# A change to a kernel

A Trainium2 kernel in raw Bass. Each change is traced through the code before it is run; then its result is given, and at the end why.

## The inputs

From the reference program:

~~~python
kernel_name = 'mk_adj_resnorm_d2_adj_r2_edbdba'
_drawn_inputs = setup_inputs
def setup_inputs(seed: int=0):
    np.random.seed(seed)
    _w = jnp.asarray
    def _rec_inputs():
        import jax
        import jax.numpy as jnp
        _gk = jax.random.key(seed)
        x = -0.0005207 + 1.001 * jax.random.normal(jax.random.fold_in(_gk, 1), (8192, 128), jnp.float32)
        _a = jax.random.bernoulli(jax.random.fold_in(_gk, 2), 0.000488281, (8192, 8192))
        _a = jnp.logical_or(_a, jnp.swapaxes(_a, -1, -2))
        _a = jnp.logical_or(_a, jnp.eye(8192, dtype=bool))
        adj = _a.astype(jnp.int32)
        return (x, adj)
    x, adj = _rec_inputs()
    def _L0_gnn_setup():
        import jax, jax.numpy as jnp
        import numpy as np
        ALPHA = 0.2
        MASK_VAL = -9000000000000000.0
        key = jax.random.key(seed)
        k1, k2, k3, k4 = jax.random.split(key, 4)
        N, Fin, Fout = (4096, 128, 128)
        h = jax.random.normal(k1, (N, Fin), dtype=jnp.float32)
        adj = jax.random.randint(k2, (N, N), 0, 2, dtype=jnp.int32)
        W = jax.random.normal(k3, (Fin, Fout), dtype=jnp.float32) * 0.06
        a = jax.random.normal(k4, (2 * Fout, 1), dtype=jnp.float32) * 0.06
        return {'h': h, 'adj': adj, 'W': W, 'a': a}
    _L0_gnn_all = _L0_gnn_setup()
    _L0_gnn_in = {k: v for k, v in _L0_gnn_all.items() if k in ('W', 'a')}
    del _L0_gnn_all
    def _L1_gnn_setup():
        import jax, jax.numpy as jnp
        import numpy as np
        N = 8192
        F_IN = 128
        F_OUT = 128
        key = jax.random.key(seed)
        k1, k2, k3 = jax.random.split(key, 3)
        x = jax.random.normal(k1, (N, F_IN), dtype=jnp.float32)
        adj = jax.random.randint(k2, (N, N), 0, 2, dtype=jnp.int32)
        stdv = np.sqrt(6.0 / (2 * F_IN + F_OUT)).astype(np.float32)
        weight = jax.random.uniform(k3, (2 * F_IN, F_OUT), dtype=jnp.float32, minval=-stdv, maxval=stdv)
        bias = jnp.zeros((F_OUT,), dtype=jnp.float32)
        return {'x': x, 'adj': adj, 'weight': weight, 'bias': bias}
    _L1_gnn_all = _L1_gnn_setup()
    _L1_gnn_in = {k: v for k, v in _L1_gnn_all.items() if k in ('weight', 'bias')}
    del _L1_gnn_all
    return {'x': x, 'adj': adj, 'L0_gnn_W': _L0_gnn_in['W'], 'L0_gnn_a': _L0_gnn_in['a'], 'L1_gnn_weight': _L1_gnn_in['weight'], 'L1_gnn_bias': _L1_gnn_in['bias']}
def setup_inputs(seed=0):
    import zlib
    import numpy as np
    out = dict(_drawn_inputs(seed))
    spreads = {'L1_gnn_bias': (0.0, 0.1)}
    factors = {}
    for name, (base, spread) in spreads.items():
        noise = np.random.default_rng([zlib.crc32(name.encode()), seed]).standard_normal(out[name].shape)
        drawn = base * np.exp(spread * noise) if base else spread * noise
        out[name] = jnp.asarray(drawn.astype(out[name].dtype))
    for name, factor in factors.items():
        out[name] = (out[name] * factor).astype(out[name].dtype)
    return out
~~~

## The kernel

This version passes the check below. Parts that the changes do not touch are left out, as marked.

~~~python
from contextlib import ExitStack
import concourse.bass as bass
from concourse import mybir
ALU = mybir.AluOpType
ACT = mybir.ActivationFunctionType
AX = mybir.AxisListType
F32 = mybir.dt.float32
BF16 = mybir.dt.bfloat16
F16 = mybir.dt.float16
F8 = mybir.dt.float8e4
U16 = mybir.dt.uint16
U8 = mybir.dt.uint8
I32 = mybir.dt.int32
P = 128
BITS = 16
WPT = P // BITS
TPG = 2
# ... lines 18 to 22 left out
UNIT = 16
HALF = 8
MASK_SLOTS = 8
EDGE_SLOTS = 4
EDGES = 0x4040
BIG = 2.0 ** 88
X_SCALE = 2.0 ** 11
E_SCALE = 2.0 ** 14
# ... lines 31 to 36 left out
ALPHA = 0.2
def adj_resnorm_kernel(nc, x, adj, w0, a0, w1, b1, consts, out):
    N, F = x.shape
    NG = N // GROUP
    NJ = N // P
    UPG = NJ // UNIT
    FD = F + 1
    ROW = 2 * FD
    WIDE_ROW = ROW + 1
    PITCH = WIDE_ROW + (-WIDE_ROW) % 8
    PARTS = 2 * F
    XB = 4
    NX = NJ // XB
    COLS = UNIT * P
    WPU = UNIT * WPR
    NR = N // ROWS
    s_dram = nc.dram_tensor("s_and_t", [2 * NJ, P], F32, kind="Internal").ap()
# ... lines 54 to 57 left out
    with ctx:
        def sb(name, shape, dt):
            return ctx.enter_context(nc.sbuf_tensor(name, shape, dt))
        def sem(name):
            return ctx.enter_context(nc.semaphore(name))
        words = sb("words", [P, NG, NJ * WPR // PAIR], U16)
        factors = sb("factors", [P, 2, NJ, PITCH], F16)
        adj_space = sb("adj_space", [P, N], I32)
        edge_ring = sb("edge_ring", [P, EDGE_SLOTS, UNIT, P], U16)
        level_ring = sb("level_ring", [P, MASK_SLOTS, HALF, P], U16)
# ... lines 68 to 70 left out
        cols = sb("cols", [P, 12, NJ], F32)
        one = sb("one", [P, 24], F32)
        mean_row = sb("mean_row", [P, FD], F32)
        part_sums = sb("part_sums", [P, TPG, ROW], F32)
# ... lines 75 to 80 left out
        wh_top = sb("wh_top", [P, NX], F32)
        x_sums = sb("x_sums", [P, NX], F32)
        wide_flag = sb("wide_flag", [P, 1], I32)
        top_low = sb("top_low", [P, 4], F32)
        wide_one = sb("wide_one", [P, 8], F32)
        ident = consts_sb[:, 0:P]
        s_col, t_col, t_big, e_col, f_col, u_col, v_col, y_col, uy_col, vy_col, e_den, f_den = \
            (cols[:, k, :] for k in range(12))
        t_max, _, wh_max, wh_one, neg_t, neg_ft, inv_wh, scale_e, ones, sum_x = (one[:, k:k + 1] for k in range(10))
# ... lines 90 to 95 stand in the diff
        scaled = row_sums[:, :, FD:FD + F]
        exp_in = part_sums[:, :, 0:F]
        wh = words[:, NG // 2:, :].rearrange("p g w -> p (g w)").bitcast(F32)[:, 0:NJ * F]\
            .rearrange("p (j f) -> p j f", f=F)
        early = words[:, 2:NG // 2, :].rearrange("p g w -> p (g w)").bitcast(F32)
        sizes, at, early_of = dict(product=3 * UNIT * F, wq=F + 2, w_turn=P, a_sb=2,
                                   s_turn=P, sum_xb=P), 0, {}
        for name, size in sizes.items():
            early_of[name] = early[:, at:at + size]
            at += size
# ... lines 106 to 111 stand in the diff
        joined = adj_space[:, :].rearrange("p (s t c) -> p s t c", s=ADJ_SLOTS, t=TILES)
        row_words = words[:, :, :].rearrange("p (n q) w -> p n (q w)", q=PAIR)
        ring_1 = adj_space[:, :].bitcast(U16).rearrange("p (s j r) -> p s j r", s=RING_1, j=UNIT)
        ring_1_bytes = ring_1.bitcast(F8)
        late = edge_ring[:, 0, :, :].rearrange("p j r -> p (j r)").bitcast(F32)
# ... lines 117 to 126 left out
        consts_in, w0_in, a0_in, w1_in, bias_in = (sem(n) for n in "consts_in w0_in a0_in w1_in bias_in".split())
        x_in_sem = [sem(f"x_in{k}") for k in range(NX // 2 + 1)]
        adj_in = [sem(f"adj_in{c}") for c in range(ADJ_SLOTS)]
        s_row_in = [sem("s_row_in0"), sem("s_row_in1")]
        s_spread, s_row_ok, wh_copied = sem("s_spread"), sem("s_row_ok"), sem("wh_copied")
        rows_in, rows1_in = sem("rows_in"), [sem("rows1_in0"), sem("rows1_in1")]
        parts_in = [sem(f"parts_in{k}") for k in range(NJ // HALF)]
        s_out, x1_out, parts_out = (sem(n) for n in "s_out x1_out parts_out".split())
        y_out = [sem("y_out0"), sem("y_out1")]
        pack_w_ok, ones_ok, half_ok = (sem(n) for n in "pack_w_ok ones_ok half_ok".split())
        w0_turned, w_turn_ok, wa_made, wa_ok = (sem(n) for n in "w0_turned w_turn_ok wa_made wa_ok".split())
        x_turned, x_t_ok, wh_made, wh_ok, top_ok = (sem(n) for n in "x_turned x_t_ok wh_made wh_ok top_ok".split())
        s_turned, s_turn_ok, sum_x_ok, sum_xb_ok = (sem(n) for n in "s_turned s_turn_ok sum_x_ok sum_xb_ok".split())
# ... lines 140 to 151 stand in the diff
            sem(n) for n in "y_ok stats_ok mv_ok var_ok rstd_ok x1_ok high_part low_part".split())
        (low_ok, spread_ok, wide_ok, wh_saved, wh_out, w_t_in, w_wh_in, w_adj_in, w_x_in, w_stored, w_parts_in, w_step,
         w_max, w_exp, w_turned, w_copied, w_sum, w_hidden, w_elu_in, w_elu, w_y, w_stats, w_mv, w_var, w_rstd, w_x1, w_high,
         w_low, w_masks) = (sem(n) for n in (
            "low_ok spread_ok wide_ok wh_saved wh_out w_t_in w_wh_in w_adj_in w_x_in w_stored w_parts_in w_step "
            "w_max w_exp w_turned w_copied w_sum w_hidden w_elu_in w_elu w_y w_stats w_mv w_var w_rstd w_x1 w_high "
            "w_low w_masks").split())
# ... lines 159 to 164 stand in the diff
        x_tiles = x.rearrange("(j p) f -> p j f", p=P)
        adj_tiles = adj.rearrange("(n t p) c -> n p t c", n=NR, t=TILES)
        out_rows = out.rearrange("(g b p) f -> g p b f", g=NG, p=P)
        x_rows = x.rearrange("(g b p) f -> g p b f", g=NG, p=P)
        x1_blocks = x1_dram.rearrange("(n b p) f -> n p b f", n=NR, p=P)
# ... lines 170 to 172 left out
        s_rows = s_dram[0:NJ, :].rearrange("(g j) p -> g (j p)", g=NG)
        t_row_dram = s_dram[NJ:2 * NJ, :].rearrange("j p -> (j p)")
        adj_rows = adj.rearrange("(i p) c -> i p c", p=P)
        x_tile, x1_tile, parts_tile = (d.rearrange("(i p) f -> i p f", p=P) for d in (x, x1_dram, parts_dram))
        wide_f32 = factors[:, :, :, :].rearrange("p k j r -> p (k j r)").bitcast(F32)
        t_all = wide_f32[:, 0:N]
        wh_all = wide_f32[:, N:N + NJ * F].rearrange("p (j f) -> p j f", f=F)
        adj_all = adj_space[:, :]
        adj_01 = adj_all.bitcast(F32)
        prob = [r[:, :, :, :].rearrange("p a j r -> p (a j r)").bitcast(F32) for r in (edge_ring, level_ring)]
        prob_t = [s_row[:, :, :].rearrange("p k r -> p (k r)"),
                  part_sums[:, :, :].rearrange("p b r -> p (b r)")[:, 0:4 * P]]
        HC = N // 2
        edge_bytes = edge_ring[:, :, :, :].bitcast(F8)
# ... lines 187 to 194 left out
        def _(sp):
# ... lines 196 to 209 left out
            for k in range(NX // 2 + 1):
                first, end = max(2 * k - 1, 0), min(2 * k + 1, NX)
                sp.dma_start(x_in[:, first:end].rearrange("p k j f -> p (k j) f"),
                             x_tiles[:, XB * first:XB * end, :]).then_inc(x_in_sem[k], 16)
# ... lines 214 to 218 left out
            with sp.If(wide > 0):
                sp.dma_start(wh_dram.rearrange("(j p) f -> p j f", p=P), wh).then_inc(wh_out, 16)
                sp.wait_ge(wh_out, 16)
            sp.sem_inc(wh_saved, 1)
# ... lines 223 to 235 left out
            GPH = HALF // TPG
            for k in range(NJ // HALF):
                sp.wait_ge(mask_used, 8 * (NG - 1) + k + 1 + MASK_SLOTS)
                if k == NJ // HALF - 2:
                    load_x(NG - 1)
                    store_x1(NG - 2)
                if k == NJ // HALF - 1:
                    store_x1(NG - 1)
                sp.wait_ge(parts_out, 16 * GPH * (k + 1))
                sp.dma_start(factors[:, 0, HALF * k:HALF * (k + 1), 0:PARTS], parts_tiles[:, HALF * k:HALF * (k + 1), :])\
# ... lines 246 to 252 left out
            with sp.If(wide > 0):
                for k in range(NJ // HALF):
                    sp.wait_ge(parts_in[k], 16)
                sp.wait_ge(mask1_ok, UPG)
                sp.sem_inc(w_max, 1)
                sp.sem_inc(w_y, 1)
                sp.sem_inc(w_stored, 32)
                sp.dma_start(t_all, t_row_dram.partition_broadcast(P)).then_inc(w_t_in, 16)
                sp.dma_start(wh_all, wh_dram.rearrange("(j p) f -> p j f", p=P)).then_inc(w_wh_in, 16)
                with sp.Fori(0, NJ) as i:
# ... lines 263 to 267 left out
                sp.wait_ge(w_stored, 32 * (NJ + 1))
                sp.dma_start(factors[:, 0, :, 0:PARTS], parts_tiles).then_inc(w_parts_in, 16)
# ... lines 270 to 291 left out
        def _(pool):
            def load_adj(n, c, first=False):
                if not first:
                    pool.wait_ge(packed, UPG * (n - 1) + c + 1)
                    pool.sem_inc(adj_free, 1)
                pool.dma_start(adj_ring[:, c, :, :], adj_tiles[n, :, :, c * COLS:(c + 1) * COLS]).then_inc(adj_in[c], 16)
            pool.memset(minus_half, -0.5).then_inc(half_ok, 1)
            pool.wait_ge(x_in_sem[NX // 2 - 3], 16)
# ... lines 300 to 305 left out
            pool.partition_all_reduce(wh_max, wh_one, P, bass.bass_isa.ReduceOp.max).then_inc(wh_max_ok, 1)
# ... lines 307 to 325 left out
            with pool.If(is_wide(pool) > 0):
                with pool.Fori(TPG, TPG * NJ + 1, TPG) as n:
# ... lines 328 to 331 left out
        def _(act):
            act.wait_ge(w0_turned, 1)
            act.activation(w_turn, turn_ps[0][:, 0:P], ACT.Copy).then_inc(w_turn_ok, 1)
            act.wait_ge(wa_made, 1)
            act.activation(wq[:, F:F + 2], turn_ps[1][:, 0:2], ACT.Copy).then_inc(wa_ok, 1)
            def copy_turned(k):
# ... lines 338 to 340 left out
                act.activation(x_t[:, k % 2, :], turn_ps[k % 2][:, :], ACT.Copy, accum_out=x_sums[:, k:k + 1])\
                    .then_inc(x_t_ok, 1)
            def copy_words(n, c):
                act.wait_ge(packed, UPG * n + c + 1)
                act.activation(row_words[:, n, c * WPU:(c + 1) * WPU], pack_ps[c % 2][:, 0:WPU], ACT.Copy)\
                    .then_inc(words_ok, 1)
            def copy_wh(k):
                act.wait_ge(wh_ok, k + 1)
                act.activation(wh[:, XB * k:XB * (k + 1), :].rearrange("p (h j) f -> p h j f", h=2),
                               wh_banks(k)[:, :, :, 0:F], ACT.Copy).then_inc(wh_copied, 1)
            def first_scores(j0, j1):
                for j in range(j0, j1):
                    if j % UNIT == 0:
                        act.wait_ge(t_big_ok, j // UNIT + 1)
                    a = act.activation(level_bytes[:, j // HALF, j % HALF, :], s_row[:, 0, :], ACT.Relu,
# ... lines 356 to 361 stand in the diff
                    act.wait_ge(s_spread, 1)
                    act.activation(s_row[:, :, :].rearrange("p k r -> p (k r)"), pack_ps[1][:, :], ACT.Copy)\
# ... lines 364 to 377 stand in the diff
                act.sem_inc(slot_free, 1)
                for j in range(HALF):
                    a = act.activation(level_bytes[:, h % MASK_SLOTS, j, :], s_row[:, slot, :], ACT.Relu,
                                       bias=t_big[:, h * HALF + j:h * HALF + j + 1], scale=-BIG,
                                       saturate=False)
                a.then_inc(score_ok, 1)
            def exponential(g):
                act.wait_ge(exp_in_ok, g + 1)
                act.activation(exp_in, exp_in, ACT.Exp).then_inc(exp_ok, 1)
            def high_parts(g, first=False):
# ... lines 388 to 390 left out
                act.activation(parts[:, :, 0:F], rows_y[:, :, :], ACT.Copy, scale=X_SCALE).then_inc(high_part, 1)
            def group(g, slot, loads, next_words, before_last=None, second=False):
                if not second:
                    act.wait_ge(s_row_in[slot], 16 * loads)
                for h in range(8):
                    if h or not second:
                        scores(g, slot, h)
                    if second and h == UPG + 1:
                        act.wait_ge(wh_saved, 1)
                        act.wait_ge(e_low_ok, UPG + 1)
                        act.wait_ge(f_low_ok, UPG + 1)
                    if h == UPG and not second:
                        high_parts(g - 2, before_last)
                    if h % 2 and h // 2 in next_words:
                        copy_words(*next_words[h // 2])
# ... lines 406 to 434 stand in the diff
            with act.Fori(2, NR - 1) as n:
                group(PAIR * n, 0, n, {1: (n, 3), 3: (n + 1, 0)})
                group(PAIR * n + 1, 1, n, {1: (n + 1, 1), 3: (n + 1, 2)})
            group(NG - 2, 0, NR - 1, {1: (NR - 1, 3)})
# ... lines 439 to 442 left out
            with act.If(is_wide(act) > 0):
                with act.Fori(0, NJ) as i:
                    act.wait_ge(w_max, i + 2)
                    for k in range(2):
                        act.activation(prob[k], prob[k], ACT.Exp, bias=neg_max, accum_out=half_sum[:, k:k + 1])\
                            .then_inc(w_exp, 1)
                    for q in range(NX):
                        act.wait_ge(w_turned, NX * i + q + 1)
                        act.wait_ge(w_sum, NX * i + q + 1)
                        act.activation(prob_t[q % 2], turn_ps[q % 2][:, :], ACT.Copy).then_inc(w_copied, 1)
                    act.wait_ge(w_elu_in, i + 1)
                    act.activation(mean_row[:, 0:F], mean_row[:, 0:F], ACT.Exp).then_inc(w_elu, 1)
                    act.wait_ge(w_x1, i + 1)
                    act.activation(parts[:, 0, 0:F], rows_y[:, 0, :], ACT.Copy, scale=X_SCALE).then_inc(w_high, 1)
            def copy_turned_1(n, first=False):
# ... lines 458 to 460 left out
                act.activation(x1_turned, turn_ps[0][:, :], ACT.Copy).then_inc(turned1_ok, 1)
            def copy_sums(n, slot, first=False):
# ... lines 463 to 465 left out
                for q in range(PAIR):
                    cs = slice(q * GROUP, (q + 1) * GROUP)
                    act.activation(sums_turned[:, cs], pack_ps[slot][:, cs], ACT.Copy).then_inc(sum_copied, 1)
            def copy_last_sums():
                act.wait_ge(proj1_ok, PAIR * (NR - 1))
                for q in range(PAIR):
                    cs = slice(q * GROUP, (q + 1) * GROUP)
                    act.wait_ge(mask1_used, UPG * NR + RING_1 + q)
                    act.activation(sums_turned[:, cs], pack_ps[1 - q][:, cs], ACT.Copy).then_inc(sum_copied, 1)
# ... lines 475 to 486 left out
        def _(pe):
            pe.sem_inc(mask_used, MASK_SLOTS)
            pe.sem_inc(mask1_used, RING_1)
# ... lines 490 to 497 left out
            def turn_x(k):
# ... lines 499 to 502 left out
                for j in range(XB):
                    m = pe.transpose(turn_ps[k % 2][:, j * P:(j + 1) * P], x_in[:, k, j, :], ident)
                m.then_inc(x_turned, 1)
            def make_wh(k):
                pe.wait_ge(x_t_ok, k + 1)
                if k >= 2:
                    pe.wait_ge(wh_copied, k - 1)
                for j in range(XB):
# ... lines 511 to 519 left out
            def pack_bits(c):
# ... lines 521 to 525 left out
                for j in range(UNIT):
# ... lines 527 to 531 left out
            def spread_s():
                pe.wait_ge(wh_ok, 1)
                for j in range(2 * TPG):
                    m = pe.matmul(pack_ps[1][:, j * P:(j + 1) * P], s_col[:, j:j + 1].to_broadcast([P, P]), ident,
# ... lines 536 to 538 left out
            for k in range(NX):
                if k + 1 < NX:
                    turn_x(k + 1)
                make_wh(k)
                if k == 2:
                    spread_s()
            pe.wait_ge(wh_ok, NX)
            pe.transpose(turn_ps[0][:, 0:P], cols[:, 0:2, :].rearrange("p k j -> p (k j)"), ident).then_inc(s_turned, 1)
            pe.wait_ge(pack_w_ok, 2 * TILES - 1)
# ... lines 548 to 561 stand in the diff
                            edge_bytes[:, (h // 2) % EDGE_SLOTS, (h % 2) * HALF + j, b * P:(b + 1) * P]
                        m = pe.matmul(acc[a][:, 0:WIDE_ROW], mask, factors[:, neg, jj, 0:WIDE_ROW],
                                      start=(jj == 0), stop=(jj == NJ - 1))
                        if h == 7 and a < 2 * TPG - 1 and j == HALF - 1:
                            m.then_inc(acc_done, 1)
                        if a == 2 * TPG - 1 and j == HALF - 1:
                            m.then_inc(mask_used, 1)
                        if pack_chunk is not None and j % 2:
                            w = pack_tile(pack_chunk, (a * HALF + j) // 2)
                if pack_chunk is not None:
                    w.then_inc(packed, 1)
            def group(g, packs):
                for c in range(UPG):
                    for h in (2 * c, 2 * c + 1):
                        n, pack_chunk = packs.get(c, (0, None)) if h % 2 else (0, None)
                        if pack_chunk is not None:
                            packable(n, pack_chunk)
                        multiply(g, h, pack_chunk=pack_chunk)
            pe.wait_ge(wh_copied, NX)
# ... lines 581 to 584 left out
            pe.wait_ge(den_hi_ok, 4)
# ... lines 586 to 599 left out
            with pe.If(wide > 0):
                pe.sem_inc(w_sum, 2)
                pe.wait_ge(low_part, NG)
                pe.wait_ge(w_wh_in, 16)
                def wide_turn(i, q):
                    pe.wait_ge(w_copied, NX * i + q + 1)
                    for j in range(XB):
                        tile = prob[q // (NX // 2)][:, (XB * (q % (NX // 2)) + j) * P:(XB * (q % (NX // 2)) + j + 1) * P]
                        m = pe.transpose(turn_ps[q % 2][:, j * P:(j + 1) * P], tile, ident)
                    m.then_inc(w_turned, 1)
                pe.sem_inc(w_copied, 2)
                with pe.Fori(0, NJ) as i:
                    pe.wait_ge(w_exp, 2 * i + 2)
                    pe.wait_ge(w_hidden, i + 1)
                    for q in range(NX):
                        wide_turn(i, q)
                        pe.wait_ge(w_copied, NX * i + q + 3)
                        for j in range(XB):
                            m = pe.matmul(acc[0][:, 0:F], prob_t[q % 2][:, j * P:(j + 1) * P], wh_all[:, XB * q + j, :],
                                          start=(q == 0 and j == 0), stop=(q == NX - 1 and j == XB - 1))
                        m.then_inc(w_sum, 1)
                pe.wait_ge(w_parts_in, 16)
                pe.wait_ge(w_masks, UPG)
# ... lines 623 to 631 stand in the diff
                        pe.wait_ge(parts_in[jj // HALF], 16)
                    for part in range(2):
                        m = pe.matmul(pack_ps[slot][:, :], factors[:, 0, jj, part * F:(part + 1) * F],
                                      ring_1_bytes[:, c, j, :], start=(jj == 0 and part == 0),
                                      stop=(jj == NJ - 1 and part == 1))
# ... lines 637 to 675 left out
            def last_block():
                n = NR - 1
                for q in range(PAIR):
                    cs = slice(q * GROUP, (q + 1) * GROUP)
                    pe.wait_ge(sum_copied, PAIR * (n - 1 + q))
                    for c in range(UPG):
                        if q == 0:
                            pe.wait_ge(mask1_ok, UPG * n + c + 1)
                        for j in range(UNIT):
                            jj = c * UNIT + j
                            for part in range(2):
                                m = pe.matmul(pack_ps[1 - q][:, cs], factors[:, 0, jj, part * F:(part + 1) * F],
                                              ring_1_bytes[:, c, j, cs], start=(jj == 0 and part == 0),
                                              stop=(jj == NJ - 1 and part == 1))
# ... lines 690 to 709 left out
        def _(dve):
            dve.memset(ones, 1.0).then_inc(ones_ok, 1)
            dve.memset(mean_row[:, F:FD], 1.0).then_inc(one_row_ok, 1)
            dve.wait_ge(consts_in, 16)
            for i, (a, e) in enumerate(((0, 0), (0, 1), (1, 0), (1, 1))):
                digit = ident.rearrange("p (a w e) -> p a w e", a=2, e=2)[:, a, :, e]
                weight = 2.0 ** (TILES * (a + 2 * e)) / F8_ONE
                if i:
                    dve.wait_ge(pack_w_ok, i)
                    dve.scalar_tensor_tensor(out=pack_w[:, 0, :], in0=digit, scalar=weight, in1=pack_w[:, 0, :],
                                             op0=ALU.mult, op1=ALU.add).then_inc(pack_w_ok, 1)
                else:
                    dve.tensor_scalar(pack_w[:, 0, :], digit, weight, None, ALU.mult).then_inc(pack_w_ok, 1)
            dve.wait_ge(pack_w_ok, TILES)
            for t in range(1, TILES):
                dve.tensor_scalar(pack_w[:, t, :], pack_w[:, 0, :], 2.0 ** t, None, ALU.mult).then_inc(pack_w_ok, 1)
            def copy_s_t(k):
                dve.wait_ge(wh_made, k + 1)
                dve.tensor_copy(cols[:, 0:2, XB * k:XB * (k + 1)].rearrange("p k (h j) -> p h j k", h=2),
                                wh_banks(k)[:, :, :, F:F + 2]).then_inc(wh_ok, 1)
            def largest_wh(k):
                dve.wait_ge(wh_copied, k + 1)
                dve.tensor_reduce(wh_top[:, k:k + 1], wh[:, XB * k:XB * (k + 1), :], AX.XY,
                                  ALU.max, apply_absolute_value=True).then_inc(top_ok, 1)
            def scaled_t(c):
# ... lines 735 to 742 stand in the diff
                    scaled_t(k // XB)
            dve.wait_ge(wh_ok, NX)
            dve.tensor_reduce(top_low[:, 1:2], t_col, AX.X, ALU.min).then_inc(low_ok, 1)
            dve.tensor_reduce(top_low[:, 0:1], t_col, AX.X, ALU.max).then_inc(t_top_ok, 1)
            dve.wait_ge(low_ok, 1)
            dve.tensor_scalar(top_low[:, 1:2], top_low[:, 1:2], -1.0, None, ALU.mult).then_inc(low_ok, 1)
            scaled_t(UPG - 1)
            largest_wh(NX - 2)
            largest_wh(NX - 1)
            dve.wait_ge(t_max_ok, 1)
            dve.tensor_scalar(neg_t, t_max, -1.0, None, ALU.mult).then_inc(neg_ok, 1)
            dve.tensor_scalar(neg_ft, t_max, -ALPHA, None, ALU.mult).then_inc(neg_ok, 1)
            dve.wait_ge(top_ok, NX)
            dve.tensor_reduce(wh_one, wh_top[:, :], AX.X, ALU.max).then_inc(wh_one_ok, 1)
            dve.tensor_scalar(t_spread, t_max, top_low[:, 3:4], None, ALU.add).then_inc(spread_ok, 1)
            dve.wait_ge(spread_ok, 1)
# ... lines 759 to 781 stand in the diff
                    for a in range(2):
                        k = TILES * a + TPG * q + b
                        at = b * (P // 2) + a * WPR
                        to = ring[:, slot, :, at:at + WPR]
# ... lines 786 to 790 left out
            def join(n, c):
                dve.wait_ge(adj_in[c], 16 * (n + 1))
                pair = joined[:, c, :, :].rearrange("p (k t) c -> p t k c", t=TPG)
                dve.scalar_tensor_tensor(out=pair[:, 0], in0=pair[:, 1], scalar=1, in1=pair[:, 0],
                                         op0=ALU.logical_shift_left, op1=ALU.bitwise_or).then_inc(joined_tiles, 1)
                dve.wait_ge(joined_tiles, UPG * (n - 1) + c + 1)
# ... lines 797 to 807 stand in the diff
            dve.wait_ge(den_ok, 2)
            for k, den in enumerate((e_den, f_den)):
                dve.tensor_copy(factors[:, k, :, F], den).then_inc(den_hi_ok, 1)
            dve.memset(factors[:, :, :, ROW:WIDE_ROW], 1.0).then_inc(edge_col_ok, 1)
            dve.wait_ge(sum_x_ok, 1)
            dve.tensor_scalar(sum_xb, ident, 0.0, sum_x, ALU.mult, ALU.add).then_inc(sum_xb_ok, 1)
            dve.wait_ge(y_ok_col, 1)
            dve.tensor_scalar(uy_col, y_col, 1.0 - ALPHA, 0.0, ALU.mult, ALU.min).then_inc(uy_ok, 1)
            dve.tensor_scalar(vy_col, y_col, ALPHA - 1.0, 0.0, ALU.mult, ALU.min).then_inc(uy_ok, 1)
            dve.wait_ge(den_hi_ok, 2)
            for k, den in enumerate((e_den, f_den)):
                dve.tensor_tensor(factors[:, k, :, ROW - 1], den, factors[:, k, :, F], ALU.subtract)\
                    .then_inc(den_hi_ok, 1)
            def last_masks_of_first():
                dve.wait_ge(mask_used, 2 * UPG)
                dve.wait_ge(words_ok, UPG)
                for k in range(2):
                    low_half(2 * UPG - 2, k, e_low_ok)
                    if k == 0:
                        unpack(0, 0, UPG - 1, edge_ring, UPG - 1).then_inc(unpacked, 1)
                    low_half(2 * UPG - 1, k, f_low_ok)
                    negative(0, UPG - 1, k)
                    positive(0, UPG - 1, k)
            def masks(n, q, c, output=None):
                g = PAIR * n + q
                dve.wait_ge(mask_used, 8 * g + 2 * c + 2)
                dve.wait_ge(words_ok, UPG * n + c + 1)
                if output == "sums":
                    add_negative(g - 1)
                unpack(n, q, c, edge_ring, c % EDGE_SLOTS).then_inc(unpacked, 1)
                if output == "softmax":
                    add_low_sums(g - 1)
                negative(g, c, 0)
                if output == "softmax":
                    find_empty(g - 1)
                negative(g, c, 1)
                if output == "softmax":
                    fill_empty(g - 1)
                positive(g, c, 0)
                if output == "softmax":
                    invert_sum(g - 1)
                positive(g, c, 1)
                if output == "softmax":
                    divide(g - 1)
            def negative(g, c, k):
# ... lines 853 to 855 left out
                dve.tensor_tensor(level, level, edge_ring[:, c % EDGE_SLOTS, k * HALF:(k + 1) * HALF, :],
                                  ALU.bitwise_and).then_inc(neg_ready, 1)
            def positive(g, c, k):
                dve.wait_ge(neg_ready, 8 * g + 2 * c + k + 1)
                edges = edge_ring[:, c % EDGE_SLOTS, k * HALF:(k + 1) * HALF, :]
                dve.tensor_tensor(edges, edges, level_ring[:, (2 * c + k) % MASK_SLOTS, :, :], ALU.bitwise_xor)\
                    .then_inc(mask_ok, 1)
            def low_of(n, done):
# ... lines 864 to 870 stand in the diff
                c, part = n // 2, n % 2
# ... lines 872 to 882 stand in the diff
                    tile = bass.ds(TPG * g + b, 1)
                    dve.wait_ge(acc_done, 3 * g + 2 * b + 1)
                    dve.tensor_copy(pos_edges[:, b:b + 1], acc[2 * b][:, ROW:WIDE_ROW])
                    dve.tensor_scalar(part_sums[:, b, :], acc[2 * b][:, 0:ROW], u_col[:, tile], None, ALU.mult)\
# ... lines 887 to 894 left out
                    dve.scalar_tensor_tensor(out=row_sums[:, b, :], in0=acc[2 * b + 1][:, 0:ROW],
                                             scalar=v_col[:, tile], in1=part_sums[:, b, :],
                                             op0=ALU.mult, op1=ALU.add).then_inc(neg_added, 1)
            def add_low_sums(g):
                dve.wait_ge(neg_added, TPG * (g + 1))
                dve.tensor_tensor(nd, nd, row_sums[:, :, FD:ROW], ALU.add).then_inc(nd_ok, 1)
            def fill_empty(g):
                dve.wait_ge(flag_ok, g + 1)
                for b in range(TPG):
                    d = dve.scalar_tensor_tensor(out=nd[:, b, :], in0=mean_row[:, :], scalar=flag[:, b:b + 1],
                                                 in1=nd[:, b, :], op0=ALU.mult, op1=ALU.add)
                d.then_inc(full_ok, 1)
            def divide(g):
                dve.wait_ge(inv_den_ok, g + 1)
                for b in range(TPG):
                    dve.tensor_scalar(hidden[:, b, :], hidden[:, b, :], inv_den[:, b:b + 1], wh_one,
                                      ALU.mult, ALU.mult).then_inc(hidden_ok, 1)
# ... lines 912 to 925 left out
            def low_parts(g):
                dve.wait_ge(high_part, g + 1)
                dve.scalar_tensor_tensor(out=parts[:, :, F:PARTS], in0=rows_y[:, :, :], scalar=X_SCALE,
                                         in1=parts[:, :, 0:F], op0=ALU.mult, op1=ALU.subtract).then_inc(low_part, 1)
# ... lines 930 to 932 left out
            def invert_sum(g):
                dve.wait_ge(full_ok, g + 1)
                dve.reciprocal(inv_den, row_sums[:, :, F]).then_inc(inv_den_ok, 1)
# ... lines 936 to 945 left out
            def normalise(g, rows, rstd_sem, done):
                dve.wait_ge(rstd_sem, TPG * (g + 1))
                for b in range(TPG):
                    dve.tensor_scalar(rows[:, b, :], rows[:, b, :], mv[:, b, 0:1], rstd[:, b:b + 1],
                                      ALU.subtract, ALU.mult).then_inc(done, 1)
            def group(n, q, joins, second=False, third=False):
                g = PAIR * n + q
                masks(n, q, 0)
# ... lines 954 to 959 left out
                masks(n, q, 1, None if second else "sums")
                if 1 in joins:
                    join(*joins[1])
                masks(n, q, 2, "softmax")
                if not second:
                    low_parts(g - 2)
                if 2 in joins:
                    join(*joins[2])
                masks(n, q, 3)
# ... lines 969 to 985 stand in the diff
            group(1, 0, {0: (1, 3), 2: (2, 0), 3: (2, 1)})
            group(1, 1, {0: (2, 2), 3: (2, 3)})
            with dve.Fori(2, NR - 1) as n:
                group(n, 0, {0: (n + 1, 0), 3: (n + 1, 1)})
# ... lines 990 to 994 left out
            def unpack_1(n, c):
                src = row_words[:, n, c * WPU:(c + 1) * WPU].rearrange("p (j w) -> p j w", j=UNIT)
# ... lines 997 to 1009 left out
            def add_x(n, slot, loads, first=False, second=False):
# ... lines 1011 to 1016 left out
                dve.tensor_tensor(y, x1_in[:, slot, :, :], bias_row.unsqueeze(1).to_broadcast([P, TILES, F]),
# ... lines 1018 to 1022 left out
            def output_1(n, q, slot):
# ... lines 1024 to 1027 left out
                for b in range(TPG):
                    d = dve.scalar_tensor_tensor(out=rows[:, b, :], in0=acc[q][:, b * F:(b + 1) * F],
                                                 scalar=inv_degree[:, bass.ds(TPG * g + b, 1)], in1=rows[:, b, :],
                                                 op0=ALU.mult, op1=ALU.add)
# ... lines 1032 to 1047 left out
            def wide_tile(i):
# ... lines 1049 to 1055 left out
                dve.wait_ge(w_sum, NX * i + 2)
                for k in range(2):
                    p, c = prob[k], slice(k * HC, (k + 1) * HC)
                    then(dve.tensor_scalar(p, t_all[:, c], cols[:, 0, bass.ds(i, 1)], None, ALU.add))
                    then(dve.scalar_tensor_tensor(out=p, in0=p, scalar=ALPHA, in1=p, op0=ALU.mult, op1=ALU.max))
                    then(dve.tensor_scalar(adj_01[:, c], adj_all[:, c], 0, None, ALU.is_gt))
                    then(dve.tensor_tensor(p, p, adj_01[:, c], ALU.mult))
                    then(dve.tensor_scalar(adj_01[:, c], adj_01[:, c], -1.0, MASKED, ALU.add, ALU.mult))
                    then(dve.tensor_tensor(p, p, adj_01[:, c], ALU.add))
                    then(dve.tensor_reduce(half_max[:, k:k + 1], p, AX.X, ALU.max))
                then(dve.tensor_reduce(row_max, half_max, AX.X, ALU.max))
                dve.tensor_scalar(neg_max, row_max, -1.0, None, ALU.mult).then_inc(w_max, 1)
                dve.wait_ge(w_exp, 2 * i + 2)
                then(dve.tensor_reduce(row_sum, half_sum, AX.X, ALU.add))
                then(dve.reciprocal(row_sum, row_sum))
                dve.wait_ge(w_sum, NX * (i + 1) + 2)
                dve.tensor_scalar(hidden[:, 0, :], acc[0][:, 0:F], row_sum, None, ALU.mult).then_inc(w_hidden, 1)
# ... lines 1073 to 1087 left out
                dve.tensor_scalar(rows_y[:, 0, :], rows_y[:, 0, :], mv[:, 0, 0:1], rstd[:, 0:1],
                                  ALU.subtract, ALU.mult).then_inc(w_x1, 1)
                dve.wait_ge(w_x1, i + 1)
                dve.wait_ge(w_high, i + 1)
                dve.scalar_tensor_tensor(out=parts[:, 0, F:PARTS], in0=rows_y[:, 0, :], scalar=X_SCALE,
                                         in1=parts[:, 0, 0:F], op0=ALU.mult, op1=ALU.subtract).then_inc(w_low, 1)
                assert steps[0] == STEPS
            with dve.If(is_wide(dve) > 0):
                dve.wait_ge(w_t_in, 16)
                dve.sem_inc(w_hidden, 1)
                with dve.Fori(0, NJ) as i:
# ... lines 1099 to 1102 left out
            dve.reciprocal(inv_degree, degree).then_inc(inv1_ok, 1)
            dve.wait_ge(inv1_ok, 1)
            dve.tensor_scalar(inv_degree, inv_degree, 1.0 / X_SCALE, None, ALU.mult).then_inc(inv1_ok, 1)
# ... lines 1106 to 1146 left out
~~~

## The check

Each version is built for the chip and then run in the instruction-level simulator with its race detector on. The run must end, and the outputs must be finite and agree with the reference within bounds. A version can fail by a data race, a semaphore race, a deadlock, NaN or inf, wrong values, a read of memory that it has not written, or a refusal by the build. The simulator fills memory that was never written with NaN and refuses most reads of bytes that still belong to an earlier tile.

## Change 1, to the kernel above

~~~diff
--- before.py
+++ after.py
@@ -90,6 +90,9 @@
         t_max, t_spread = top_low[:, 2:3], wide_one[:, 7:8]
         half_max, row_max, neg_max, half_sum, row_sum = (wide_one[:, a:b] for a, b in ((0, 2), (2, 3), (3, 4), (4, 6), (6, 7)))
         minus_half, inv_den, flag, var_eps, rstd, pos_edges = (one[:, k:k + 2] for k in range(10, 22, 2))
+        own = part_sums[:, 0, 0:7 * NJ // UNIT].rearrange("p (k c) -> p k c", k=7)
+        own_max, own_neg, own_neg_f = (own[:, k, :] for k in range(3))
+        ratios, scales = own[:, 3:5, :], own[:, 5:7, :]
         degree, inv_degree = y_col, uy_col
         nd = row_sums[:, :, 0:FD]
         hidden = row_sums[:, :, 0:F]
@@ -106,6 +109,11 @@
         product = early_of["product"].rearrange("p (k j f) -> p k j f", k=3, f=F)
         x_in = factors[:, 1, :, :].rearrange("p j r -> p (j r)").bitcast(F32)[:, 0:NJ * F]\
             .rearrange("p (k j f) -> p k j f", k=NX, f=F)
+        spare = edge_ring[:, :, :, :].rearrange("p s j r -> p (s j r)").bitcast(F32)\
+            .rearrange("p (k j f) -> p k j f", k=2, f=F)
+        product_at = [product[:, 0], product[:, 1], spare[:, 0], spare[:, 1],
+                      product[:, 2], product[:, 0], product[:, 1], product[:, 2]]
+        freed_by = {5: 0, 6: 1, 7: 4}
         x_t = product[:, 2, 0:2 * XB, :].rearrange("p (k j) f -> p k (j f)", k=2)
         wq, w_turn, a_sb, s_turn, sum_xb = (early_of[n] for n in ("wq", "w_turn", "a_sb", "s_turn", "sum_xb"))
         adj_ring = adj_space[:, :].bitcast(U8).rearrange("p (s t c) -> p s t c", s=ADJ_SLOTS, t=TILES)
@@ -140,12 +148,12 @@
         mean_made, mean_ok, one_row_ok = (sem(n) for n in "mean_made mean_ok one_row_ok".split())
         t_top_ok, t_max_ok, wh_one_ok, wh_max_ok = (sem(n) for n in "t_top_ok t_max_ok wh_one_ok wh_max_ok".split())
         neg_ok, y_ok_col, uy_ok, exp_cols_ok, t_big_ok = (sem(n) for n in "neg_ok y_col_ok uy_ok exp_cols_ok t_big_ok".split())
-        guard_ok, inv_ok, scale_ok, den_ok, den_hi_ok = (sem(n) for n in "guard_ok inv_ok scale_ok den_ok den_hi_ok".split())
+        scale_ok, den_ok, den_hi_ok = (sem(n) for n in "scale_ok den_ok den_hi_ok".split())
         product_ok, high_ok, e_low_ok, f_low_ok = (
             sem(n) for n in "product_ok high_ok e_low_ok f_low_ok".split())
         joined_tiles, joined_ok, packed, words_ok, unpacked = (sem(n) for n in "joined_tiles joined_ok packed words_ok unpacked".split())
         score_ok, mask_ok, mask_used, acc_done, neg_ready = (sem(n) for n in "score_ok mask_ok mask_used acc_done neg_ready".split())
-        slot_free, masks_there, sums_read, adj_free = (sem(n) for n in "slot_free masks_there sums_read adj_free".split())
+        slot_free, operands_there, adj_free = (sem(n) for n in "slot_free operands_there adj_free".split())
         pos_scaled, neg_added, nd_ok, flag_ok, full_ok, inv_den_ok, hidden_ok, exp_in_ok, exp_ok, elu_ok = (
             sem(n) for n in "pos_scaled neg_added nd_ok flag_ok full_ok inv_den_ok hidden_ok exp_in_ok exp_ok elu_ok".split())
         y_ok, stats_ok, mv_ok, var_ok, rstd_ok, x1_ok, high_part, low_part = (
@@ -159,6 +167,7 @@
         mask1_ok, mask1_used, sum_copied, inv1_ok, turned1, turned1_ok, proj_x_ok, proj1_ok, biased, xb1_ok = (
             sem(n) for n in ("mask1_ok mask1_used sum_copied inv1_ok turned1 turned1_ok proj_x_ok "
                              "proj1_ok biased xb1_ok").split())
+        own_max_ok, own_exp_ok, ratio_ok = (sem(n) for n in "own_max_ok own_exp_ok ratio_ok".split())
         edge_col_ok, degree_ok = sem("edge_col_ok"), sem("degree_ok")
         y1_ok, stats1_ok, mv1_ok, var1_ok, rstd1_ok, out_ok = (
             sem(n) for n in "y1_ok stats1_ok mv1_ok var1_ok rstd1_ok out_ok".split())
@@ -356,6 +365,12 @@
                                        bias=t_big[:, j:j + 1], scale=-BIG, saturate=False)
                     if j % HALF == HALF - 1:
                         a.then_inc(score_ok, 1)
+            def own_exponentials(c):
+                js = slice(UNIT * c, UNIT * (c + 1))
+                act.wait_ge(own_max_ok, 3 * (c + 1))
+                act.activation(e_col[:, js], t_col[:, js], ACT.Exp, bias=own_neg[:, c:c + 1]).then_inc(own_exp_ok, 1)
+                act.activation(f_col[:, js], t_col[:, js], ACT.Exp, bias=own_neg_f[:, c:c + 1], scale=ALPHA)\
+                    .then_inc(own_exp_ok, 1)
             for k in range(NX):
                 copy_turned(k)
                 if k == 4:
@@ -364,14 +379,17 @@
                         .then_inc(s_row_ok, 1)
                 if k:
                     copy_wh(k - 1)
+                if k % XB == 1 and k > 1:
+                    own_exponentials(k // XB - 1)
             copy_wh(NX - 1)
             act.wait_ge(s_row_ok, 1)
             act.wait_ge(s_turned, 1)
             act.activation(s_turn, turn_ps[0][:, 0:P], ACT.Copy).then_inc(s_turn_ok, 1)
+            own_exponentials(UPG - 1)
             first_scores(0, 2)
             act.wait_ge(neg_ok, 2)
-            act.activation(e_col, t_col, ACT.Exp, bias=neg_t).then_inc(exp_cols_ok, 1)
-            act.activation(f_col, t_col, ACT.Exp, bias=neg_ft, scale=ALPHA).then_inc(exp_cols_ok, 1)
+            act.activation(ratios[:, 0, :], own_max, ACT.Exp, bias=neg_t).then_inc(ratio_ok, 1)
+            act.activation(ratios[:, 1, :], own_max, ACT.Exp, bias=neg_ft, scale=ALPHA).then_inc(ratio_ok, 1)
             first_scores(2, 10)
             def scores(g, slot, h):
                 act.wait_ge(mask_used, 8 * g + h + 1)
@@ -406,29 +424,33 @@
                     if h == 6:
                         exponential(g - 1)
             def high_of(n):
+                c, k = n // 2, n % 2
                 act.wait_ge(product_ok, n + 1)
-                act.wait_ge(scale_ok, 1)
-                act.activation(factors[:, n % 2, (n // 2) * UNIT:(n // 2 + 1) * UNIT, 0:F], product[:, n % 3, :, :],
-                               ACT.Copy, scale=scale_e).then_inc(high_ok, 1)
+                act.wait_ge(scale_ok, 4)
+                act.activation(factors[:, k, c * UNIT:(c + 1) * UNIT, 0:F], product_at[n],
+                               ACT.Copy, scale=scales[:, k, c:c + 1]).then_inc(high_ok, 1)
             copy_words(0, 0)
             high_of(0)
             high_of(1)
+            high_of(2)
             copy_words(0, 1)
-            first_scores(10, 30)
+            first_scores(10, 20)
+            high_of(3)
+            first_scores(20, 32)
+            high_of(4)
             act.wait_ge(uy_ok, 2)
             act.activation(u_col, uy_col, ACT.Exp).then_inc(exp_cols_ok, 1)
             act.activation(v_col, vy_col, ACT.Exp).then_inc(exp_cols_ok, 1)
-            high_of(2)
-            high_of(3)
-            first_scores(30, 50)
+            first_scores(32, 40)
+            high_of(5)
             copy_words(0, 2)
-            high_of(4)
-            high_of(5)
-            first_scores(50, 64)
+            high_of(6)
+            first_scores(40, 54)
             copy_words(0, 3)
+            first_scores(54, 60)
+            high_of(7)
+            first_scores(60, 64)
             scores(1, 1, 0)
-            high_of(6)
-            high_of(7)
             group(1, 1, 0, {3: (1, 0)}, second=True)
             group(2, 0, 1, {0: (1, 1), 1: (1, 2), 3: (1, 3)}, before_last=True)
             group(3, 1, 1, {0: (2, 0), 1: (2, 1), 3: (2, 2)})
@@ -548,14 +570,14 @@
             pack_bits(0)
             def multiply(g, h, factors_in=False, first=False, pack_chunk=None):
                 pe.wait_ge(mask_ok, 8 * g + h + 1)
-                pe.sem_inc(masks_there, 1)
+                pe.sem_inc(operands_there, 1)
                 for a in range(2 * TPG):
                     b, neg = a // 2, a % 2
                     if factors_in and a < 2:
                         pe.wait_ge((e_low_ok, f_low_ok)[neg], min(h // 2, UPG - 1) + h // 7 + 1)
                     if h == 0 and not first:
                         pe.wait_ge(neg_added if neg else pos_scaled, TPG * (g - 1) + b + 1)
-                        pe.sem_inc(sums_read, 1)
+                        pe.sem_inc(operands_there, 1)
                     for j in range(HALF):
                         jj = h * HALF + j
                         mask = level_bytes[:, h % MASK_SLOTS, j, b * P:(b + 1) * P] if neg else \
@@ -623,9 +645,9 @@
             def multiply_1(n, slot, c, first=False):
                 if c == 0 and not first:
                     pe.wait_ge(sum_copied, PAIR * (n - 1))
-                    pe.sem_inc(sums_read, 1)
+                    pe.sem_inc(operands_there, 1)
                 pe.wait_ge(mask1_ok, UPG * n + c + 1)
-                pe.sem_inc(masks_there, 1)
+                pe.sem_inc(operands_there, 1)
                 for j in range(UNIT):
                     jj = c * UNIT + j
                     if first and j % HALF == 0 and slot == 0:
@@ -735,8 +757,32 @@
                 dve.wait_ge(wh_ok, XB * (c + 1))
                 js = slice(UNIT * c, UNIT * (c + 1))
                 dve.tensor_scalar(t_big[:, js], t_col[:, js], -BIG, None, ALU.mult).then_inc(t_big_ok, 1)
+            def own_maxima(c):
+                dve.wait_ge(wh_ok, XB * (c + 1))
+                dve.tensor_reduce(own_max[:, c:c + 1], t_col[:, UNIT * c:UNIT * (c + 1)], AX.X, ALU.max)\
+                    .then_inc(own_max_ok, 1)
+                dve.wait_ge(own_max_ok, 3 * c + 1)
+                dve.tensor_scalar(own_neg[:, c:c + 1], own_max[:, c:c + 1], -1.0, None, ALU.mult).then_inc(own_max_ok, 1)
+                dve.tensor_scalar(own_neg_f[:, c:c + 1], own_max[:, c:c + 1], -ALPHA, None, ALU.mult)\
+                    .then_inc(own_max_ok, 1)
+            def make_product(n, pieces=None):
+                c, k = n // 2, n % 2
+                dve.wait_ge(wh_copied, XB * (c + 1))
+                dve.wait_ge(own_exp_ok, 2 * c + k + 1)
+                if n in freed_by:
+                    dve.wait_ge((e_low_ok, f_low_ok)[freed_by[n] % 2], freed_by[n] // 2 + 1)
+                a, b = (0, UNIT) if pieces is None else (XB * pieces[0], XB * pieces[1])
+                js = slice(c * UNIT + a, c * UNIT + b)
+                d = dve.tensor_tensor(product_at[n][:, a:b, :], wh[:, js, :],
+                                      (e_col, f_col)[k][:, js].unsqueeze(2).to_broadcast([P, b - a, F]), ALU.mult)
+                if b == UNIT:
+                    d.then_inc(product_ok, 1)
             for k in range(NX):
                 copy_s_t(k)
+                if k % XB == XB - 1:
+                    own_maxima(k // XB)
+                if k >= 6:
+                    make_product((k - 6) // XB, ((k - 6) % XB, (k - 6) % XB + 1))
                 if 0 < k < NX - 1:
                     largest_wh(k - 1)
                 if k % XB == XB - 1 and k < NX - 1:
@@ -759,23 +805,13 @@
             dve.tensor_scalar(wide_flag[:, :], t_spread, WIDEST, None, ALU.is_gt).then_inc(wide_ok, 1)
             def scale_of_wh():
                 dve.wait_ge(wh_max_ok, 1)
-                dve.tensor_scalar(wh_one, wh_max, 1e-30, None, ALU.max).then_inc(guard_ok, 1)
-                dve.wait_ge(guard_ok, 1)
-                dve.reciprocal(inv_wh, wh_one).then_inc(inv_ok, 1)
-                dve.wait_ge(inv_ok, 1)
-                dve.tensor_scalar(scale_e, inv_wh, E_SCALE, None, ALU.mult).then_inc(scale_ok, 1)
-            def make_product(n):
-                c, k = n // 2, n % 2
-                js = slice(c * UNIT, (c + 1) * UNIT)
-                if n == 0:
-                    dve.wait_ge(wh_copied, NX)
-                if n < 3:
-                    dve.wait_ge(exp_cols_ok, k + 1)
-                else:
-                    dve.wait_ge((e_low_ok, f_low_ok)[(n - 3) % 2], (n - 3) // 2 + 1)
-                dve.tensor_tensor(product[:, n % 3, :, :], wh[:, js, :],
-                                  (e_col, f_col)[k][:, js].unsqueeze(2).to_broadcast([P, UNIT, F]), ALU.mult)\
-                    .then_inc(product_ok, 1)
+                dve.tensor_scalar(wh_one, wh_max, 1e-30, None, ALU.max).then_inc(scale_ok, 1)
+                dve.wait_ge(scale_ok, 1)
+                dve.reciprocal(inv_wh, wh_one).then_inc(scale_ok, 1)
+                dve.wait_ge(ratio_ok, 2)
+                dve.tensor_scalar(ratios, ratios, E_SCALE, None, ALU.mult).then_inc(scale_ok, 1)
+                dve.wait_ge(scale_ok, 3)
+                dve.tensor_scalar(scales, ratios, inv_wh, None, ALU.mult).then_inc(scale_ok, 1)
             def unpack(n, q, c, ring, slot):
                 src = row_words[:, n, c * WPU:(c + 1) * WPU].rearrange("p (j w) -> p j w", j=UNIT)
                 for b in range(TPG):
@@ -797,11 +833,14 @@
                 dve.scalar_tensor_tensor(out=joined[:, c, 0, :], in0=joined[:, c, TPG, :], scalar=TPG,
                                          in1=joined[:, c, 0, :], op0=ALU.logical_shift_left, op1=ALU.bitwise_or)\
                     .then_inc(joined_ok, 1)
-            make_product(0)
+            make_product(2, (2, XB))
             scale_of_wh()
-            make_product(1)
-            for col, den in ((e_col, e_den), (f_col, f_den)):
-                dve.tensor_scalar(den, col, E_SCALE, None, ALU.mult).then_inc(den_ok, 1)
+            make_product(3)
+            make_product(4)
+            dve.wait_ge(own_exp_ok, 2 * UPG)
+            for k, (col, den) in enumerate(((e_col, e_den), (f_col, f_den))):
+                dve.tensor_tensor(den.rearrange("p (c j) -> p c j", j=UNIT), col.rearrange("p (c j) -> p c j", j=UNIT),
+                                  ratios[:, k, :].unsqueeze(2).to_broadcast([P, UPG, UNIT]), ALU.mult).then_inc(den_ok, 1)
             dve.wait_ge(x_t_ok, NX)
             dve.tensor_reduce(sum_x, x_sums[:, :], AX.X, ALU.add).then_inc(sum_x_ok, 1)
             dve.tensor_scalar(y_col, s_col, t_max, None, ALU.add).then_inc(y_ok_col, 1)
@@ -864,7 +903,7 @@
                 c, k = n // 2, n % 2
                 js = slice(c * UNIT, (c + 1) * UNIT)
                 dve.wait_ge(high_ok, n + 1)
-                dve.scalar_tensor_tensor(out=factors[:, k, js, FD:FD + F], in0=product[:, n % 3, :, :], scalar=scale_e,
+                dve.scalar_tensor_tensor(out=factors[:, k, js, FD:FD + F], in0=product_at[n], scalar=scales[:, k, c:c + 1],
                                          in1=factors[:, k, js, 0:F], op0=ALU.mult, op1=ALU.subtract)\
                     .then_inc(done, 1)
             def low_half(n, k, done):
@@ -872,11 +911,12 @@
                 js = slice(c * UNIT + k * HALF, c * UNIT + (k + 1) * HALF)
                 dve.wait_ge(high_ok, n + 1)
                 dve.scalar_tensor_tensor(out=factors[:, part, js, FD:FD + F],
-                                         in0=product[:, n % 3, k * HALF:(k + 1) * HALF, :], scalar=scale_e,
+                                         in0=product_at[n][:, k * HALF:(k + 1) * HALF, :],
+                                         scalar=scales[:, part, c:c + 1],
                                          in1=factors[:, part, js, 0:F], op0=ALU.mult, op1=ALU.subtract).then_inc(done, 1)
             def add_negative(g, first=False):
                 if first:
-                    dve.wait_ge(exp_cols_ok, 4)
+                    dve.wait_ge(exp_cols_ok, 2)
                 else:
                     dve.wait_ge(y_ok, g)
                 for b in range(TPG):
@@ -969,17 +1009,25 @@
                 if 3 in joins:
                     join(*joins[3])
                 elu_and_residual(g - 1, second)
-            for c in range(UPG - 1):
-                low_of(2 * c, e_low_ok)
-                low_of(2 * c + 1, f_low_ok)
-                masks(0, 0, c)
-                make_product(2 * c + 2)
-                make_product(2 * c + 3)
+            low_of(0, e_low_ok)
+            low_of(1, f_low_ok)
+            low_of(2, e_low_ok)
+            dve.wait_ge(e_low_ok, 2)
+            masks(0, 0, 0)
+            low_of(3, f_low_ok)
+            masks(0, 0, 1)
+            make_product(5)
+            make_product(6)
+            low_of(4, e_low_ok)
+            low_of(5, f_low_ok)
+            dve.wait_ge(f_low_ok, 2)
+            masks(0, 0, 2)
+            make_product(7)
             last_masks_of_first()
             dve.wait_ge(mean_made, 1)
             dve.tensor_scalar(mean_row[:, 0:F], turn_ps[1][:, 0:F], 1.0 / N, inv_wh, ALU.mult, ALU.mult)\
                 .then_inc(mean_ok, 1)
-            dve.wait_ge(exp_cols_ok, 4)
+            dve.wait_ge(exp_cols_ok, 2)
             dve.wait_ge(mean_ok, 1)
             dve.wait_ge(one_row_ok, 1)
             group(0, 1, {0: (1, 0), 1: (1, 1), 2: (1, 2)}, second=True)
~~~

### Trace

1. Hunks in order.
 - `own` (28 F32 columns of `part_sums[:, 0]`) holds `own_max`, `own_neg`, `own_neg_f`, `ratios` and `scales`.
 - `spare` views `edge_ring` as two F32 product buffers; `product_at` and `freed_by` are tables.
 - Semaphores: `guard_ok`, `inv_ok`, `masks_there` and `sums_read` go; `operands_there`, `own_max_ok`, `own_exp_ok` and `ratio_ok` come.
 - ScalarE: `own_exponentials(c)`, ratio exponentials, a new `high_of`, a new interleaving of `first_scores`, `copy_words` and `high_of`.
 - TensorE: only the marker semaphores change, `masks_there` and `sums_read` both becoming `operands_there`.
 - VectorE: `own_maxima`, products made inside the `copy_s_t` loop, a new scale chain, new `den`, `low_of` and `low_half` using `scales`, `exp_cols_ok` 4 becoming 2, and an unrolled first group.

2. Shapes. `NJ`=64, `UNIT`=16, `UPG`=4, `NX`=16. `7 * NJ // UNIT` is 28, viewed as 7 by 4. `edge_ring` is 4*16*128 U16, 16384 bytes, or 4096 F32, which is 2*16*128. So `spare[:, 0]` is slots 0 and 1, and `spare[:, 1]` is slots 2 and 3. `scales[:, k, c:c + 1]` is [P,1], legal as a ScalarE scale and as a VectorE pointer scalar. All new operands lie in SBUF. Four semaphores leave and four enter.

3. Does the VectorE loop stall against ScalarE? At `k=3`, `own_maxima(0)` takes `own_max_ok` to 3. ScalarE calls `own_exponentials` at k=5, 9 and 13 (c=0, 1, 2) and c=3 after the loop, needing 3, 6, 9 and 12; VectorE gives these at k=3, 7, 11 and 15. At VectorE k=6, `make_product(0, (0, 1))` needs `wh_copied` 4, from ScalarE iteration 4, and `own_exp_ok` 1, from ScalarE iteration 5. That iteration's `copy_wh(4)` needs `wh_ok` 5, already given by VectorE k=4. At k=10, n=1 needs `own_exp_ok` 2; at k=14, n=2 needs `wh_copied` 8 and `own_exp_ok` 3, from ScalarE k=9. At k=15 the second piece of n=2 follows. No cycle in the printed lines.

4. Are all pieces of products 0 to 2 made? k=6..9 give n=0, k=10..13 give n=1, k=14 and 15 give pieces 0 and 1 of n=2, and `make_product(2, (2, XB))` gives the rest. Only `b == UNIT` increments `product_ok`, so the order of counts is n=0, 1, 2, then 3 and 4. Earlier pieces precede the increment on VectorE's FIFO; the Trainium skill's ScalarE/VectorE queues are strict FIFO.

5. `product[:, 2]` shares bytes with `x_t`. Can product 4 overwrite live `x_t`? `make_product(4)` follows the loop, where `copy_s_t(15)` waited `wh_made` 16, so TensorE has finished with `x_t`. Products 0 and 1 use `product[:, 0]` and `[:, 1]`, apart from `x_t` and from the other pieces of `early`, which start after all 6144 columns.

6. The scale chain. `scale_ok` counts 1 (`wh_one`), 2 (`inv_wh`), 3 (`ratios` times `E_SCALE`) and 4 (`scales`), all from VectorE in order. The waits are 1, then `ratio_ok` 2, then 3. ScalarE waits 4 in `high_of`. The ratio exponentials run after `neg_ok` 2 and after `own_max_ok` 12, so `own_max` is fully written. VectorE's `neg_t` and `neg_ft` come before `scale_of_wh`, and ScalarE issues the ratios before `copy_words(0, 0)`. No cycle.

7. Values. Product is wh*exp(t-own); scale is exp(own-tmax)*E_SCALE/wh_max, giving the old quantity. For f, the bias is -ALPHA*own and the ratio exp(ALPHA*own-ALPHA*tmax). `den` multiplies `e_col` by the ratio that already holds `E_SCALE`, matching the old `col * E_SCALE`. `dve.wait_ge(own_exp_ok, 2 * UPG)` covers all of `e_col` and `f_col`. Exponents are at most zero, so no overflow.

8. Are the `edge_ring` slots free when `unpack` writes them? `low_of(2)` is the second `e_low_ok` increment and itself waits `high_ok` 3. `dve.wait_ge(e_low_ok, 2)` precedes `masks(0, 0, 0)`, which writes slot 0; slot 1 follows. `low_of(3)` waits `high_ok` 4 and makes `f_low_ok` 2. The `f_low_ok` 2 wait precedes `masks(0, 0, 2)`, slot 2; slot 3 comes in `last_masks_of_first`. Both readers of each product are therefore ordered. The definition of `late`'s early users lies outside the printed lines.

9. Buffer reuse. Product 5 takes product 0's bytes after `e_low_ok` 1; product 6 takes 1's after `f_low_ok` 1; product 7 takes 4's after `e_low_ok` 3, made by `low_of(4)`, issued two steps earlier. Each low part waited its `high_ok`, so ScalarE's read is done too.

10. ScalarE against VectorE, first group. `masks(0, 0, 0)` needs scores to j=15: `first_scores(10, 20)`, reached after `high_of(2)`, whose product exists. `low_of(3)` needs `high_of(3)`, next. `masks(0, 0, 1)` needs j=31: `first_scores(20, 32)`. `high_of(4)` has product 4. `uy_ok` 2 is set before any mask. `high_of(5)` needs `make_product(5)`, issued after `masks(0, 0, 1)`. `high_of(6)` needs product 6, next. `masks(0, 0, 2)` needs `copy_words(0, 2)` and j=47, from `first_scores(40, 54)`; neither waits on those masks. `high_of(7)` waits `product_ok` 8, issued after `masks(0, 0, 2)`. The last scores follow it. `first_scores` covers 0 to 64 without gaps.

11. TensorE packing of words could lean on masks. `copy_words(0, 3)` at most needs masks through c=2, since the c=3 masks wait `words_ok` 4; those need score 6, already issued. `e_low_ok` for h=7 is 5: low parts 0, 2, 4 and two halves of 6, unchanged; likewise `f_low_ok`. The packing lines themselves are left out.

12. Does `add_negative(0)` overwrite `own` in `part_sums[:, 0]` too early? It needs `acc_done` 1, which follows TensorE's h=7 wait on `mask_ok` 8. On VectorE that increment stands after `low_half(7, 1)`, the last `scales` reader, which had waited `high_ok` 8, ScalarE's last `scales` read. `own_neg` and `own_max` ended earlier through `own_exp_ok` and `ratio_ok`, and `ratios` through `den_ok`. Closed.

13. `copy_words(1, 0)` overwrites the early product region at h=7 of the second group. Its step at h=5 waits `e_low_ok` and `f_low_ok` of 5, so every product reader is done. `exp_cols_ok` now receives only `u_col` and `v_col`, so the two printed waits for 2 agree with it.

14. The riskiest access is `unpack` writing `edge_ring` over products 2 and 3; the explicit waits on `e_low_ok` 2 and `f_low_ok` 2 close it, with `high_ok` inside `low_of`. The residual risk is an unseen early use of `edge_ring` or `part_sums`. The forecast is a pass.

Verdict before the run: it passes the check (chance of passing: 86 in 100).

### Result

The version passed the check.

## Why change 1 passed

A near version failed with a data race:

~~~text
RaceCondition: Single-core race (core 0)
WRITE(edge_ring) without proper synchronization with prior op READ(edge_ring) which is DVE instruction #97, but this WRITE is only synchronized with DVE instructions through #88.
[cut]
~~~

From that version to this one:

~~~diff
--- before.py
+++ after.py
@@ -1013,4 +1013,5 @@
             low_of(1, f_low_ok)
             low_of(2, e_low_ok)
+            dve.wait_ge(e_low_ok, 2)
             masks(0, 0, 0)
             low_of(3, f_low_ok)
@@ -1020,4 +1021,5 @@
             low_of(4, e_low_ok)
             low_of(5, f_low_ok)
+            dve.wait_ge(f_low_ok, 2)
             masks(0, 0, 2)
             make_product(7)
~~~

The riskiest change places products 2 and 3 in `edge_ring`: `spare[:, 0]` covers slots 0 and 1, `spare[:, 1]` slots 2 and 3. `low_of(2)` reads the first on VectorE, and `unpack` inside `masks(0, 0, 0)` then writes slot 0 on the same engine.

The waits inside `masks` do not order that pair. `mask_used` 2 is met by `pe.sem_inc(mask_used, MASK_SLOTS)`, and `words_ok` comes from ScalarE. `dve.wait_ge(e_low_ok, 2)` does order it: `low_of(2)` makes the second `e_low_ok` increment.

The near version lacked that line and `dve.wait_ge(f_low_ok, 2)`. Its message names a WRITE of `edge_ring` against a READ by DVE instruction #97, with synchronization only through #88. Likely this is slot 0 against `low_of(2)`.

The rule comes from the message: program order on VectorE does not by itself order a later write after an earlier read. The skill's VectorE page measures a related hazard, a same-engine read after a write; it does not measure this write after a read.

The `f_low_ok` wait orders slot 2 against `low_of(3)`; a version lacking only that line is not run.

On a chip. No chip run of this version is shown, and a pass in the simulator leaves that open.

The trace in hindsight. The forecast was right. Step 8 decided it, naming both waits and counting both increments correctly; step 14 named the same access as the riskiest.

Step 9 is false in one count: `low_of(4)` "issued two steps earlier". It is three calls before `make_product(7)`, with `low_of(5)` and `masks(0, 0, 2)` between. The wait on `e_low_ok` 3 still holds.

Step 10's "neither waits on those masks" rests partly on left-out packing lines, since `copy_words(0, 2)` waits for `packed`; step 11 admits this. The pass settles that doubt in the simulator, and step 8's and step 14's doubts about unseen early users of `edge_ring` and `part_sums`.

To carry over. When a change lends a ring's slots to scratch data, check that a wait or an explicit drain that covers the last scratch reader stands before the first ring write, even when reader and writer are both on VectorE.
